# A change to a kernel

A Trainium2 kernel in raw Bass. Each change is traced through the code before it is run; then its result is given, and at the end why.

## The inputs

The reference program's inputs, by name, type and shape:

~~~text
L0_attn_x: float32 [2, 1024, 512]
L0_attn_wq: float32 [512, 512]
L0_attn_bq: float32 [512]
L0_attn_wk: float32 [512, 512]
L0_attn_bk: float32 [512]
L0_attn_wv: float32 [512, 512]
L0_attn_bv: float32 [512]
L0_attn_wo: float32 [512, 512]
L0_attn_bo: float32 [512]
L0_ffn_W_router: float32 [512, 8]
L0_ffn_W_gate: float32 [512, 1376]
L0_ffn_W_up: float32 [512, 1376]
L0_ffn_W_down: float32 [1376, 512]
L0_ffn_sA_gate: float32 [512, 8]
L0_ffn_sB_gate: float32 [8, 1376]
L0_ffn_sA_up: float32 [512, 8]
L0_ffn_sB_up: float32 [8, 1376]
L0_ffn_sA_down: float32 [1376, 8]
L0_ffn_sB_down: float32 [8, 512]
L0_ffn_A_gate: float32 [8, 512, 8]
L0_ffn_B_gate: float32 [8, 8, 1376]
L0_ffn_A_up: float32 [8, 512, 8]
L0_ffn_B_up: float32 [8, 8, 1376]
L0_ffn_A_down: float32 [8, 1376, 8]
L0_ffn_B_down: float32 [8, 8, 512]
L0_ffn_expert_bias: float32 [8]
~~~

## The kernel

This version passes the check below. Parts that the changes do not touch are left out, as marked.

~~~python
import math
from contextlib import ExitStack
import concourse.bass as bass
from concourse import mybir
ALU = mybir.AluOpType
ACT = mybir.ActivationFunctionType
F32 = mybir.dt.float32
F32R = mybir.dt.float32r
P = 128
BATCH, SEQ, D = 2, 1024, 512
TOK = BATCH * SEQ
KD = D // P
TILES = TOK // P
TB = SEQ // P
GT = 4
GN = GT * P
GROUPS = TOK // GN
GB = GROUPS // BATCH
HEADS, DK = 16, 32
E, R = 8, 8
TOP_K = 2
ER = E * R
DFF = 1376
FC = -(-DFF // P)
NZ = 2 * ER + 2 * R + E
AUG = P + 1
UPW = 2 * KD * P
UPB = 2 * 2 * P
UPC = UPW + UPB
DNC = D + ER + R
SH = ER
SL = ER + R
SH2 = 96
EPS_LN, EPS = 1e-5, 1e-8
RSCALE = 1.0 / R
STAGE2_LOADS = 8
WO_HALF = {TILES - 2: (0, 1), TILES - 1: (2, 3)}
ROUTE_STEPS = 10
INPUTS = {
    "x": (TOK, D), "wkT": (P, KD, D), "wvT": (P, KD, D), "wqT": (P, KD, D), "woT": (P, KD, D),
    "bk": (1, D), "bv": (1, D), "bo": (1, D), "bq": (P, KD), "a_all": (P, KD, NZ), "ebias": (1, E),
    "ffn_up": (P, FC, UPC), "ffn_dn": (P, FC, DNC), "b_dn": (P, 2, D),
    "ident": (P, P), "headmask": (P, P), "headcol": (P, KD, HEADS), "headrow": (P, KD, P), "earlier": (1, E, E),
}
def program(nc, dram, out, scr_x, scr_z, scr_att):
    ctx = ExitStack()
    with ctx:
        def sem(name):
            return ctx.enter_context(nc.semaphore(name))
        def sb(name, shape, dt=F32):
            return ctx.enter_context(nc.sbuf_tensor(name, shape, dt))
        ident = sb("ident_sb", [P, P])
        wtok = sb("wtok", [P, TILES, E])
        bdn = sb("bdn", [P, 2, D], F32R)
        dn_raw = sb("dn_raw", [P, FC, DNC])
        kvacc = sb("kvacc", [P, BATCH, KD, AUG])
        bo_b = sb("bo_b", [P, D])
        bq_c = sb("bq_c", [P, KD])
        nbq = sb("nbq", [P, KD])
        place = [-(-nc.sbuf_base // 32) * 32]
        def at(name, shape, dt=F32):
            size = 4 * math.prod(shape[1:])
            t = nc.alloc_sbuf_tensor_at(name, shape, dt, offset=place[0])
            place[0] += -(-size // 32) * 32
            assert place[0] <= nc.sbuf_usable_end, (name, place[0])
            return t
# ... lines 67 to 69 left out
        LATE = -(-2 * KD * D // UPC)
# ... lines 71 to 74 left out
        place[0] = base
        x3 = at("x3", [P, GT, 2, KD, P], F32R)
        m_h = at("m_h", [P, BATCH, KD, D], F32R)
        wq_at = place[0]
        wq_h = at("wq_h", [P, KD, D], F32R)
        wq_l = at("wq_l", [P, KD, D], F32R)
        qexp = at("qexp", [P, 2, GN])
        den = qexp[:, 0, :]
        m_l_at = place[0]
        m_l = at("m_l", [P, BATCH, KD, D], F32R)
        ksel = at("ksel", [P, BATCH, KD, HEADS])
        hrow = at("hrow", [P, KD, P], F32R)
        qf_at = place[0]
        qf = at("qf", [P, KD, GN])
        qn_h = at("qn_h", [P, KD, GN], F32R)
        qn_l = at("qn_l", [P, KD, GN], F32R)
        end_at = place[0]
        kcur = at("kcur", [P, KD, HEADS])
        rr = at("rr", [P, GN], F32R)
        x3r = at("x3r", [P, GT, D])
        place[0] = m_l_at
        w_raw = at("w_raw", [P, 2, KD, D])
        raw_end = place[0]
        place[0] = end_at
        hmask = at("hmask", [P, P])
        hcol = at("hcol", [P, KD, HEADS])
        hrow_raw = at("hrow_raw", [P, KD, P])
        bdn_raw = at("bdn_raw", [P, 2, D])
        bv_b = at("bv_b", [P, D])
        place[0] = base
        wk_h = at("wk_h", [P, KD, D], F32R)
        wk_l = at("wk_l", [P, KD, D], F32R)
        wv_h = at("wv_h", [P, KD, D], F32R)
        wv_l = at("wv_l", [P, KD, D], F32R)
        a_h = at("a_h", [P, KD, NZ], F32R)
        a_l = at("a_l", [P, KD, NZ], F32R)
        a_raw = at("a_raw", [P, KD, NZ])
        xt = at("xt", [P, 2, 2, KD, P], F32R)
        xt_h, xt_l = xt[:, :, 0], xt[:, :, 1]
        bk_b = at("bk_b", [P, D])
        xn = at("xn", [P, D])
        assert place[0] <= m_l_at
        place[0] = raw_end
        kexp = at("kexp", [P, D])
        assert place[0] <= qf_at
        place[0] = qf_at
        kf = at("kf", [P, 2, D])
        vf = at("vf", [P, 2, KD, AUG])
        stage2_at = place[0]
        kvm = at("kvm", [P, BATCH, KD, P])
        kvt_h = at("kvt_h", [P, KD, P], F32R)
        kvt_l = at("kvt_l", [P, KD, P], F32R)
        place[0] = stage2_at
        xin = at("xin", [P, 2, D])
        kb = at("kb", [P, D])
        krelu = at("krelu", [P, D])
        stats = at("stats", [P, 6])
        mv = at("mv", [P, 2])
        vare = at("vare", [P, 1])
        rstd = at("rstd", [P, 1])
        mhalf = at("mhalf", [P, 1])
        epsln, one, minus, eps, lora_rank = (at(n, [P, 1]) for n in ("epsln", "one", "minus", "eps", "lora_rank"))
        spare = at("spare", [P, 1])
        eb_b = at("eb_b", [P, E])
        earlier = at("earlier_sb", [P, E, E])
        zraw = at("zraw", [P, NZ])
        rexp = at("rexp", [P, E])
        rden1 = at("rden1", [P, E])
# ... lines 143 to 146 left out
        rank = at("rank", [P, E])
        sel = at("sel", [P, E])
        ssum = at("ssum", [P, 4])
        zf = at("zf", [P, 2, ER])
        zs = at("zs", [P, 2, R])
        zst = at("zst", [P, 2, 2, P], F32R)
        zt = at("zt", [P, 2 * 2, P], F32R)
        assert place[0] <= end_at, (place[0], end_at)
        place[0] = base
        x4 = at("x4", [P, 2, GT, 2, KD, P], F32R)
        assert place[0] <= wq_at
        up_h = at("up_h", [P, 2, UPC], F32R)
        up_l = at("up_l", [P, 2, UPW], F32R)
        assert place[0] <= m_l_at, (place[0], m_l_at)
        z4 = at("z4", [P, GT, 2 * 2, P], F32R)
        assert place[0] <= m_l_at + 4 * KD * D
        dn_h = at("dn_h", [P, 2, DNC], F32R)
        dn_l = at("dn_l", [P, 2, DNC], F32R)
        place[0] = max(place[0], qf_at)
        silu = at("silu", [P, GN])
        hf = at("hf", [P, GN])
        hid_h = at("hid_h", [P, 2, GN], F32R)
        hid_l = at("hid_l", [P, 2, GN], F32R)
        res = at("res", [P, GT, D])
        zdc = at("zdc", [ER + R, GN])
        zdf = at("zdf", [P, GT, ER])
        zds = at("zds", [P, GT, R])
        zdst = at("zdst", [P, GT, 2, P], F32R)
        zdt = at("zdt", [P, 2, GT, P], F32R)
        bank = [ctx.enter_context(nc.psum_tensor(f"bank{i}", [P, 512], F32)) for i in range(2)]
        pair = ctx.enter_context(nc.psum_tensor("bank23", [P, 2, 512], F32))
        bank += [pair[:, 0, :], pair[:, 1, :]]
        bank += [ctx.enter_context(nc.psum_tensor(f"bank{i}", [P, 512], F32)) for i in range(4, 8)]
        ps_kvt, ps_m = bank[7], [[bank[4], bank[5]] * 2, [bank[3], bank[7], bank[6], bank[1]]]
        ps_xt, ps_k, ps_kv, ps_v, ps_z, ps_zt = bank[0], bank[1], pair, bank[4], bank[5], bank[6]
        ps_q, ps_den, ps_exp, ps_att = [bank[0], bank[1]], bank[2], [bank[4], bank[5]], [bank[6], bank[7]]
        ps_out, ps_zd, ps_g, ps_u, ps_t = bank[0:4], bank[4], bank[5], bank[6], bank[7]
        consts_in = sem("consts_in")
        ident_in = sem("ident_in")
        wk_in = sem("wk_in")
        wv_in = sem("wv_in")
        a_in = sem("a_in")
        bn_done = sem("bn_done")
        rr_clear = sem("rr_clear")
        dene_done = sem("dene_done")
        late_clear = sem("late_clear")
        wseth_done = sem("wseth_done")
        wsetl_done = sem("wsetl_done")
        xin_in = [sem("xin_even"), sem("xin_odd")]
        ln_stats = sem("ln_stats")
        ln_rstd = sem("ln_rstd")
        ln_done = sem("ln_done")
        xt_ready = sem("xt_ready")
        xth_done = sem("xth_done")
        xtl_done = sem("xtl_done")
        k_ready = sem("k_ready")
        kb_done = sem("kb_done")
        kexp_done = sem("kexp_done")
        kf_done = sem("kf_done")
        v_ready = sem("v_ready")
        vf_done = sem("vf_done")
        z_ready = sem("z_ready")
        zraw_done = sem("zraw_done")
        rexp_done = sem("rexp_done")
        zf_done = sem("zf_done")
        zhi_done = sem("zhi_done")
        zst_done = sem("zst_done")
        kv_ready = sem("kv_ready")
        kvacc_done = sem("kvacc_done")
        zt_ready = sem("zt_ready")
        zt_done = sem("zt_done")
        scr_xd = [sem("scr_x_even"), sem("scr_x_odd")]
        scr_zd = sem("scr_zd")
        route_step = sem("route_step")
        rden1_done = sem("rden1_done")
        score_done = sem("score_done")
        ahead_done = sem("ahead_done")
        rank_done = sem("rank_done")
        sel_done = sem("sel_done")
        route_done = sem("route_done")
        krelu_done = sem("krelu_done")
        vare_done = sem("vare_done")
        s2_in = sem("s2_in")
        ksel_done = sem("ksel_done")
        nbq_done = sem("nbq_done")
        up_in = sem("up_in")
        dn_in = sem("dn_in")
        kvm_done = sem("kvm_done")
        kvt_ready = sem("kvt_ready")
        kvt_h_done = sem("kvt_h_done")
        kvt_l_done = sem("kvt_l_done")
        m_ready = sem("m_ready")
        m_h_done = sem("m_h_done")
        m_l_done = sem("m_l_done")
# ... lines 241 to 292 left out
        out_done = sem("out_done")
        def wait(eng, s, value):
            if not isinstance(value, int) or value > 0:
                eng.wait_ge(s, value)
        def tiles(eng, body):
            body(0, 0, 0)
            body(1, 0, 1)
            with eng.Fori(0, TILES // 2 - 2) as p:
                body(2 * p + 2, p + 1, 0)
                body(2 * p + 3, p + 1, 1)
            for t in range(TILES - 2, TILES):
                body(t, t // 2, t % 2)
        def behind(t, n):
            return not isinstance(t, int) or t >= n
        def ahead(t, n):
            return not isinstance(t, int) or t + n < TILES
        block = ctx.enter_context(nc.Block())
        @block.sync
        def _(sp):
            def load_x(t, s):
                sp.dma_start(xin[:, s, :], dram["x"][bass.ds(t * P, P), :]).then_inc(xin_in[s], 16)
# ... lines 314 to 317 left out
            sp.dma_start(w_raw[:, 1], dram["wvT"]).then_inc(wv_in, 16)
            sp.dma_start(a_raw[:], dram["a_all"]).then_inc(a_in, 16)
            sp.wait_ge(ln_done, 1)
            load_x(2, 0)
            def x3_load(g):
                sp.dma_start(x3[:].rearrange("p t i k n -> p t (i k n)").bitcast(F32), scr_x[:, bass.ds(g * GT, GT)]
                             ).then_inc(x3_in, 16)
            def store_z(t):
                sp.wait_ge(zt_done, t + 1)
                sp.dma_start(scr_z[:, bass.ds(t, 1)], zt[:].rearrange("p (o k) n -> p o (k n)", o=1).bitcast(F32)
                             ).then_inc(scr_zd, 16)
            def stage1(t, s, more=True):
                if more:
                    sp.wait_ge(ln_done, t + 2)
                    load_x(t + 3, 1 - s)
                sp.wait_ge(xtl_done, t + 1)
                sp.dma_start(scr_x[:, bass.ds(t, 1)], xt[:, s:s + 1].rearrange("p o i k n -> p o (i k n)").bitcast(F32)
                             ).then_inc(scr_xd[s], 16)
# ... lines 336 to 338 left out
            for dst, name in ((bv_b, "bv"), (bo_b, "bo")):
                sp.dma_start(dst[:], dram[name].to_broadcast([P, D])).then_inc(s2_in, 16)
            sp.wait_ge(wsetl_done, 2 * KD)
            sp.dma_start(w_raw[:, 0], dram["woT"]).then_inc(s2_in, 16)
            sp.dma_start(w_raw[:, 1], dram["wqT"]).then_inc(s2_in, 16)
            def load_ffn(c):
                sp.dma_start(up_raw[:, bass.ds(c, 1)], dram["ffn_up"][:, bass.ds(c, 1)]).then_inc(up_in, 16)
                sp.dma_start(dn_raw[:, bass.ds(c, 1)], dram["ffn_dn"][:, bass.ds(c, 1)]).then_inc(dn_in, 16)
# ... lines 347 to 364 left out
            def x4_load(g):
                sp.dma_start(x4[:, bass.ds(g % 2, 1)].rearrange("p o t i k n -> p (o t) (i k n)").bitcast(F32),
                             scr_x[:, bass.ds(g * GT, GT)]).then_inc(x4_in, 16)
            def z4_load(g):
                sp.dma_start(z4[:].rearrange("p t k n -> p t (k n)").bitcast(F32), scr_z[:, bass.ds(g * GT, GT)]
                             ).then_inc(z4_in, 16)
            def x3r_load(t, s):
                sp.dma_start(x3r[:, s, :], dram["x"][bass.ds(t * P, P), :]).then_inc(x3r_in[s], 16)
            def att_store(g, more):
                for j in range(GT):
                    t = g * GT + j
                    sp.wait_ge(att_done, t + 1)
                    sp.dma_start(scr_att[bass.ds(t * P, P), :], x3r[:, j, :]).then_inc(att_out, 16)
                if more:
                    sp.wait_ge(att_out, 16 * GT * (g + 1))
                    for j in range(GT):
                        x3r_load((g + 1) * GT + j, j)
# ... lines 382 to 400 left out
            def res_load(g):
                sp.dma_start(res[:], scr_att[bass.ds(g * GN, GN), :].rearrange("(j p) n -> p j n", p=P)).then_inc(res_in, 16)
            def store(g):
                for j in range(GT):
                    sp.wait_ge(o_done, g * GT + j + 1)
                    sp.dma_start(out[bass.ds((g * GT + j) * P, P), :], res[:, j, :]).then_inc(out_done, 16)
# ... lines 407 to 419 left out
        def _(pool):
# ... lines 421 to 423 left out
            nc.gpsimd.memset(zst[:].bitcast(F32), 0.0)
            nc.gpsimd.memset(vf[:, :, :, P:AUG], 1.0)
            nc.gpsimd.memset(mhalf[:], -0.5).then_inc(vare_done, 1)
            pool.wait_ge(vare_done, 1)
            def rstd_of(t):
                pool.wait_ge(ln_stats, t + 1)
                nc.gpsimd.tensor_tensor(vare[:], mv[:, 1:2], epsln[:], ALU.add).then_inc(vare_done, 1)
                pool.wait_ge(vare_done, t + 2)
                nc.gpsimd.tensor_tensor(rstd[:], vare[:], mhalf[:], ALU.pow).then_inc(ln_rstd, 1)
            tt = nc.gpsimd.tensor_tensor
            def links(t):
                done = 0
                def link(ins):
                    nonlocal done
                    done += 1
                    ins.then_inc(route_step, 1)
                    pool.wait_ge(route_step, t * ROUTE_STEPS + done)
                return link
# ... lines 442 to 472 left out
            def key_sums(g):
                wait(pool, den_ready, g)
                nc.gpsimd.tensor_copy(kcur[:], ksel[:, bass.ds(g // GB, 1)].rearrange("p o k n -> p (o k) n")
                                      ).then_inc(kcur_done, 1)
            def residual(g):
                for j in range(GT):
                    pool.wait_ge(x3r_in[j], 16 * (g + 1))
                    nc.gpsimd.tensor_tensor(x3r[:, j, :], x3r[:, j, :], bo_b[:], ALU.add).then_inc(xbo_done, 1)
            pool.wait_ge(bdn_done, 1)
            pool.wait_ge(ksel_done, BATCH)
            def normalised_lo(g):
                for c in range(KD):
                    pool.wait_ge(qnh_done, g * KD + c + 1)
                    tt(qn_l[:, c, :], qf[:, c, :], qn_h[:, c, :].bitcast(F32), ALU.subtract).then_inc(qnl_done, 1)
# ... lines 487 to 495 left out
        def _(act):
            def round_to(dst, src):
                return nc.scalar.activation(dst, src, ACT.Copy)
            def shared_cols(st):
                return st[:, :, 1, SH:].rearrange("p a (b c) -> p a b c", c=32)[:, :, :, 0:R]
            def tokens_hi(t, s, uses):
                act.wait_ge(xt_ready, t + 1)
                wait(act, scr_xd[s], 16 * uses)
                round_to(xt_h[:, s].rearrange("p k n -> p (k n)"), ps_xt[:]).then_inc(xth_done, 1)
            def lora_hi(t):
                act.wait_ge(zf_done, t + 1)
                round_to(zst[:, :, :, 0:ER], zf[:].unsqueeze(2).to_broadcast([P, 2, 2, ER]))
                round_to(shared_cols(zst), zs[:].unsqueeze(2).to_broadcast([P, 2, 2, R])).then_inc(zhi_done, 1)
            def lora_out(t):
                act.wait_ge(zt_ready, t + 1)
                act.wait_ge(scr_zd, 16 * (t + 1))
                round_to(zt[:].rearrange("p k n -> p (k n)"), ps_zt[:]).then_inc(zt_done, 1)
            def stage1(t, half, s):
                first = isinstance(t, int) and t == 0
                if first:
                    tokens_hi(1, 1, 0)
                if isinstance(t, int) and t in WO_HALF:
                    act.wait_ge(s2_in, 16 * STAGE2_LOADS)
                    for k in WO_HALF[t]:
                        round_to(wo_h[:, k], w_raw[:, 0, k]).then_inc(woh_done, 1)
                act.wait_ge(kb_done, t + 1)
                nc.scalar.activation(krelu[:], kb[:], ACT.Relu, scale=-1.0).then_inc(krelu_done, 1)
                act.wait_ge(krelu_done, t + 1)
                wait(act, kf_done, t)
                nc.scalar.activation(kexp[:], krelu[:], ACT.Exp, scale=-1.0).then_inc(kexp_done, 1)
                if ahead(t, 1) and not first:
                    tokens_hi(t + 1, 1 - s, half + s)
                if behind(t, 2):
                    lora_out(t - 2)
                act.wait_ge(v_ready, t + 1)
                round_to(vf[:, s, :, 0:P], ps_v[:].rearrange("p (k n) -> p k n", n=P)).then_inc(vf_done, 1)
                if behind(t, 1):
                    lora_hi(t - 1)
                act.wait_ge(zraw_done, t + 1)
                nc.scalar.activation(rexp[:], zraw[:, NZ - E:], ACT.Exp, scale=-1.0).then_inc(rexp_done, 1)
            act.sem_inc(scr_zd, 16)
            act.wait_ge(wk_in, 16)
            for k in range(KD):
                round_to(wk_h[:, k], w_raw[:, 0, k]).then_inc(wseth_done, 1)
                if k == 0:
                    tokens_hi(0, 0, 0)
            act.wait_ge(wv_in, 16)
            for k in range(KD):
                round_to(wv_h[:, k], w_raw[:, 1, k]).then_inc(wseth_done, 1)
            act.wait_ge(a_in, 16)
            round_to(a_h[:], a_raw[:]).then_inc(wseth_done, 1)
            tiles(act, stage1)
            def kvt_hi(b):
                act.wait_ge(kvt_ready, b + 1)
                wait(act, m_ready, b * KD)
                round_to(kvt_h[:].rearrange("p k n -> p (k n)"), ps_kvt[:]).then_inc(kvt_h_done, 1)
            def m_hi(b, cs):
                for c in cs:
                    act.wait_ge(m_ready, b * KD + c + 1)
                    round_to(m_h[:, b, c], ps_m[b][c][:]).then_inc(m_h_done, 1)
            kvt_hi(0)
            act.wait_ge(z_ready, TILES)
            for s in range(2):
                act.wait_ge(scr_xd[s], 16 * TILES // 2)
            for k in range(KD):
                round_to(wq_h[:, k], w_raw[:, 1, k]).then_inc(wqh_done, 1)
            lora_out(TILES - 2)
            def queries(g, cs=range(KD)):
                for c in cs:
                    n = g * KD + c
                    act.wait_ge(q_ready, n + 1)
                    wait(act, q_done, n - 1)
                    nc.scalar.activation(qexp[:, c % 2, :], ps_q[c % 2][:], ACT.Relu, scale=-1.0,
                                         bias=nbq[:, c:c + 1]).then_inc(qrelu_done, 1)
                    act.wait_ge(qrelu_done, n + 1)
                    nc.scalar.activation(qexp[:, c % 2, :], qexp[:, c % 2, :], ACT.Exp, scale=-1.0).then_inc(qexp_done, 1)
            def normalised(g, more=True):
                act.wait_ge(rden_done, g + 1)
                round_to(rr[0:HEADS, :], den[0:HEADS, :]).then_inc(rrh_done, 1)
                wait(act, att_ready, g * GT)
                for c in range(KD):
                    if c == 2 and more:
                        queries(g + 1, (0,))
                    act.wait_ge(qn_done, g * KD + c + 1)
                    round_to(qn_h[:, c, :], qf[:, c, :]).then_inc(qnh_done, 1)
            def split_up(c, s, through):
                act.wait_ge(u_ready, through + 1)
                round_to(up_h[:, s, :], up_raw[:, bass.ds(c, 1), :].rearrange("p o n -> p (o n)")).then_inc(uph_done, 1)
            m_hi(0, (0, 1))
            round_to(hrow[:], hrow_raw[:]).then_inc(hrow_done, 1)
            act.wait_ge(nbq_done, 1)
            queries(0, (0,))
            m_hi(0, (2, 3))
            round_to(bdn[:], bdn_raw[:]).then_inc(bdnh_done, 1)
            kvt_hi(1)
            queries(0, (1,))
# ... lines 592 to 606 left out
            def split_dn(c, s, through):
                act.wait_ge(d_done, through + 1)
                round_to(dn_h[:, s, :], dn_raw[:, bass.ds(c, 1), :].rearrange("p o n -> p (o n)")).then_inc(dnh_done, 1)
            def chunk(n, c, s, first=False, last=False, before=None):
                start = isinstance(n, int) and n == 0
                if not last and not start:
                    split_up(c + 1, 1 - s, n)
                if not start:
                    split_dn(c, s, n if first else n - 1)
                    act.wait_ge(h_done, n + 1)
                act.wait_ge(g_ready, n + 1)
                nc.scalar.activation(silu[:], ps_g[:], ACT.Silu).then_inc(silu_done, 1)
                if start:
                    act.wait_ge(att_done, TILES)
                    split_dn(c, s, 0)
                if before is not None:
                    stack_hi(before)
                act.wait_ge(h_done, n + 2)
                round_to(hid_h[:, s, :], hf[:]).then_inc(hidh_done, 1)
                if last:
                    split_up(0, 0, n + 1)
            def lora_copy(g):
                act.wait_ge(zd_ready, g + 1)
                round_to(zdc[:], ps_zd[0:ER + R, :]).then_inc(zdc_done, 1)
            def stack_hi(g):
                act.wait_ge(zdf_done, g + 1)
                round_to(zdst[:, :, :, 0:ER], zdf[:].unsqueeze(2).to_broadcast([P, GT, 2, ER]))
                round_to(shared_cols(zdst), zds[:].unsqueeze(2).to_broadcast([P, GT, 2, R])).then_inc(zdh_done, 1)
            def stack_out(g):
                act.wait_ge(zdt_ready, g + 1)
                round_to(zdt[:, 0].rearrange("p k n -> p (k n)"), ps_t[:])
                round_to(zdt[:, 1].rearrange("p k n -> p (k n)"), ps_zd[:]).then_inc(zdt_done, 1)
            def group(g, before=None):
                n = g * FC
                if before is not None:
                    lora_copy(before)
                chunk(n, 0, 0, first=True, before=before)
                if before is not None:
                    stack_out(before)
                chunk(n + 1, 1, 1)
                with act.Fori(0, (FC - 3) // 2) as i:
                    chunk(n + 2 * i + 2, 2 * i + 2, 0)
                    chunk(n + 2 * i + 3, 2 * i + 3, 1)
                chunk(n + FC - 1, FC - 1, 0, last=True)
# ... lines 651 to 662 left out
        def _(dve):
            def sub(dst, a, b):
                return nc.vector.tensor_tensor(dst, a, b.bitcast(F32), ALU.subtract)
            def stats_of(t, s, uses):
                dve.wait_ge(xin_in[s], 16 * (uses + 1))
                nc.vector.bn_stats(stats[:], xin[:, s, :]).then_inc(bn_done, 1)
                dve.wait_ge(bn_done, t + 1)
                wait(dve, ln_done, t)
                nc.vector.memset(spare[:], 0.0)
                nc.vector.bn_aggr(mv[:], stats[:]).then_inc(ln_stats, 1)
            def normalise(t, s):
                dve.wait_ge(ln_rstd, t + 1)
                wait(dve, xt_ready, t)
                nc.vector.tensor_scalar(xn[:], xin[:, s, :], mv[:, 0:1], rstd[:], ALU.subtract, ALU.mult
                                        ).then_inc(ln_done, 1)
            def tokens_lo(t, s):
                dve.wait_ge(xth_done, t + 1)
                sub(xt_l[:, s].rearrange("p k n -> p (k n)"), ps_xt[:], xt_h[:, s].rearrange("p k n -> p (k n)")
                    ).then_inc(xtl_done, 1)
            def key_values(t, pair):
                dve.wait_ge(kv_ready, t + 1)
                acc = kvacc[:, bass.ds(pair // (TB // 2), 1)].rearrange("p o (a b) n -> p (o a) (b n)", b=2)
                nc.vector.tensor_tensor(acc, acc, ps_kv[:, :, 0:2 * AUG], ALU.add).then_inc(kvacc_done, 1)
                dve.wait_ge(kvacc_done, pair + 2)
            def stack_lo(st, zf_, zs_):
                sub(st[:, :, 0, ER:2 * ER], zf_[:], st[:, :, 0, 0:ER])
                return sub(st[:, :, 1, SL:SL + R], zs_[:], st[:, :, 1, SH:SH + R])
            def compare(t):
                dve.wait_ge(rden1_done, t + 1)
                nc.vector.reciprocal(score[:], rden1[:]).then_inc(score_done, 1)
                dve.wait_ge(score_done, 2 * t + 1)
                nc.vector.tensor_tensor(biased[:], score[:], eb_b[:], ALU.add).then_inc(score_done, 1)
                dve.wait_ge(score_done, 2 * t + 2)
                other = biased[:].unsqueeze(1).to_broadcast([P, E, E])
                own = biased[:].unsqueeze(2).to_broadcast([P, E, E])
                nc.vector.tensor_tensor(gt[:], other, own, ALU.is_gt)
                nc.vector.tensor_tensor(eq[:], other, own, ALU.is_equal).then_inc(ahead_done, 1)
            def select(t):
                dve.wait_ge(rank_done, t + 1)
                nc.vector.scalar_tensor_tensor(sel[:], rank[:], float(TOP_K), score[:], ALU.is_lt, ALU.mult
                                               ).then_inc(sel_done, 1)
            def lora_weighted(t):
                dve.wait_ge(route_done, t + 1)
                nc.vector.tensor_scalar(zs[:], zraw[:, 2 * ER:2 * ER + 2 * R].rearrange("p (a r) -> p a r", a=2),
                                        RSCALE, None, ALU.mult)
                weight = wtok[:, bass.ds(t, 1), :].unsqueeze(3).to_broadcast([P, 1, E, R])
                for a in range(2):
                    last = nc.vector.tensor_tensor(
                        zf[:, a:a + 1].rearrange("p a (e r) -> p a e r", e=E),
                        zraw[:, a * ER:(a + 1) * ER].rearrange("p (a e r) -> p a e r", a=1, e=E), weight, ALU.mult)
                last.then_inc(zf_done, 1)
            def lora_lo(t):
                dve.wait_ge(zf_done, t + 1)
                dve.wait_ge(zhi_done, t + 1)
                stack_lo(zst, zf, zs).then_inc(zst_done, 1)
            def stage1(t, half, s):
                first = isinstance(t, int) and t == 0
                if not first:
                    compare(t - 1)
                    select(t - 1)
                dve.wait_ge(k_ready, t + 1)
                nc.vector.tensor_tensor(kb[:], ps_k[:], bk_b[:], ALU.add).then_inc(kb_done, 1)
                if first:
                    tokens_lo(1, 1)
                if ahead(t, 2):
                    stats_of(t + 2, s, half + 1)
                else:
                    for k in WO_HALF[t]:
                        dve.wait_ge(woh_done, k + 1)
                        sub(wo_l[:, k], w_raw[:, 0, k], wo_h[:, k]).then_inc(wol_done, 1)
                dve.wait_ge(kexp_done, t + 1)
                nc.vector.scalar_tensor_tensor(kf[:, s, :], kb[:], 0.0, kexp[:], ALU.max, ALU.add).then_inc(kf_done, 1)
                if ahead(t, 1) and not first:
                    tokens_lo(t + 1, 1 - s)
                if isinstance(t, int) and t == TILES - 2:
                    heads_of(0)
                if not first:
                    lora_weighted(t - 1)
                if ahead(t, 2):
                    normalise(t + 2, s)
                if not first:
                    lora_lo(t - 1)
                dve.wait_ge(z_ready, t + 1)
                nc.vector.tensor_copy(zraw[:], ps_z[:, 0:NZ]).then_inc(zraw_done, 1)
                if s == 0 and not first:
                    key_values(t - 1, half - 1)
            stats_of(0, 0, 0)
            normalise(0, 0)
            for k in range(KD):
                dve.wait_ge(wseth_done, k + 1)
                sub(wk_l[:, k], w_raw[:, 0, k], wk_h[:, k]).then_inc(wsetl_done, 1)
                if k == 0:
                    tokens_lo(0, 0)
            stats_of(1, 1, 0)
            for k in range(KD):
                dve.wait_ge(wseth_done, KD + k + 1)
                sub(wv_l[:, k], w_raw[:, 1, k], wv_h[:, k]).then_inc(wsetl_done, 1)
                if k == 1:
                    normalise(1, 1)
            dve.wait_ge(wseth_done, 2 * KD + 1)
            sub(a_l[:], a_raw[:], a_h[:]).then_inc(wsetl_done, 1)
            dve.sem_inc(kvacc_done, 1)
            dve.wait_ge(consts_in, 64)
            def heads_of(b):
                for c in range(KD):
                    nc.vector.scalar_tensor_tensor(kvm[:, b, c, :], bv_b[:, c * P:(c + 1) * P], kvacc[:, b, c, P:AUG],
                                                   kvacc[:, b, c, 0:P], ALU.mult, ALU.add).then_inc(kvb_done, 1)
                dve.wait_ge(kvb_done, (b + 1) * KD)
                nc.vector.tensor_tensor(kvm[:, b], kvm[:, b], hmask[:].unsqueeze(1).to_broadcast([P, KD, P]),
                                        ALU.mult).then_inc(kvm_done, 1)
            nc.vector.tensor_scalar(nbq[:], bq_c[:], -1.0, None, ALU.mult).then_inc(nbq_done, 1)
            tiles(dve, stage1)
            def kvt_lo(b):
                dve.wait_ge(kvt_h_done, b + 1)
                sub(kvt_l[:].rearrange("p k n -> p (k n)"), ps_kvt[:], kvt_h[:].rearrange("p k n -> p (k n)")
                    ).then_inc(kvt_l_done, 1)
            def m_lo(b, cs):
                for c in cs:
                    dve.wait_ge(m_h_done, b * KD + c + 1)
                    sub(m_l[:, b, c], ps_m[b][c][:], m_h[:, b, c]).then_inc(m_l_done, 1)
            def queries(g, cs=range(KD)):
                for c in cs:
                    n = g * KD + c
                    dve.wait_ge(qrelu_done, n + 1)
                    wait(dve, qnl_done, n - KD + 1)
                    nc.vector.tensor_scalar(qf[:, c, :], ps_q[c % 2][:], bq_c[:, c:c + 1], 0.0, ALU.add, ALU.max
                                            ).then_inc(qmax_done, 1)
                    dve.wait_ge(qmax_done, n + 1)
                    dve.wait_ge(qexp_done, n + 1)
                    nc.vector.tensor_tensor(qf[:, c, :], qf[:, c, :], qexp[:, c % 2, :], ALU.add).then_inc(q_done, 1)
            def attention(g, js, banks=ps_att):
                for j in js:
                    t = g * GT + j
                    dve.wait_ge(att_ready, t + 1)
                    dve.wait_ge(xbo_done, t + 1)
                    nc.vector.tensor_tensor(x3r[:, j, :], x3r[:, j, :], banks[j % 2][:], ALU.add
                                            ).then_inc(att_done, 1)
            def group(g, first=False, then=None):
                if not first:
                    queries(g, (1, 2, 3))
                    attention(g - 1, (0, 1))
                if then is not None:
                    then()
                dve.wait_ge(den_ready, g + 1)
                nc.vector.tensor_scalar(den[0:HEADS, :], ps_den[0:HEADS, :], EPS, None, ALU.add).then_inc(dene_done, 1)
                dve.wait_ge(dene_done, g + 1)
                nc.vector.reciprocal(den[0:HEADS, :], den[0:HEADS, :]).then_inc(rden_done, 1)
                dve.wait_ge(rden_done, g + 1)
                dve.wait_ge(rrh_done, g + 1)
                sub(rr[DK:DK + HEADS, :], den[0:HEADS, :], rr[0:HEADS, :]).then_inc(rr_done, 1)
                if first:
                    dve.wait_ge(scr_zd, 16 * (TILES + 1))
                else:
                    attention(g - 1, (2, 3))
                def scaled(c):
                    dve.wait_ge(exp_ready, g * KD + c + 1)
                    nc.vector.tensor_tensor(qf[:, c, :], qf[:, c, :], ps_exp[c % 2][:], ALU.mult).then_inc(qn_done, 1)
                for c in range(KD):
                    if c == 2 and first:
                        m_lo(1, (2, 3))
                    if c == 3 and then is None:
                        queries(g + 1, (0,))
                    scaled(c)
            kvt_lo(0)
            key_values(TILES - 1, TILES // 2 - 1)
            for k in range(KD):
                dve.wait_ge(wqh_done, k + 1)
                sub(wq_l[:, k], w_raw[:, 1, k], wq_h[:, k]).then_inc(wql_done, 1)
            m_lo(0, (0, 1))
            heads_of(1)
# ... lines 833 to 844 left out
            for r0, r1 in ((0, ER), (SH2, P)):
                last = sub(bdn[r0:r1, 1], bdn_raw[r0:r1, 1], bdn[r0:r1, 1])
            last.then_inc(bdn_done, 1)
            queries(0, (2, 3))
# ... lines 849 to 855 left out
            def split_up(c, s, nth):
                raw = up_raw[:, bass.ds(c, 1), :].rearrange("p o n -> p (o n)")
                dve.wait_ge(uph_done, nth)
                sub(up_l[:, s, :], raw[:, 0:UPW], up_h[:, s, 0:UPW])
                for r0, r1 in ((0, ER), (SH2, P)):
                    rows = up_h[r0:r1, s, UPW:].rearrange("p (a b n) -> p a b n", a=2, b=2)[:, :, 1]
                    last = sub(rows, raw[r0:r1, UPW:].rearrange("p (a b n) -> p a b n", a=2, b=2)[:, :, 1], rows)
                last.then_inc(upl_done, 1)
            def split_dn(c, s, nth):
                dve.wait_ge(dnh_done, nth)
                sub(dn_l[:, s, :], dn_raw[:, bass.ds(c, 1), :].rearrange("p o n -> p (o n)"), dn_h[:, s, :]
                    ).then_inc(dnl_done, 1)
            def chunk(n, c, s, last=False, due=None):
                start = isinstance(n, int) and n == 0
                if not last and not start:
                    split_up(c + 1, 1 - s, n + 2)
                split_dn(c, s, n + 1)
                if due is not None:
                    due()
                dve.wait_ge(silu_done, n + 2)
# ... lines 876 to 879 left out
                dve.wait_ge(hidh_done, n + 2)
                sub(hid_l[:, s, :], hf[:], hid_h[:, s, :]).then_inc(hidl_done, 1)
                if last:
                    split_up(0, 0, n + 2)
            def lora_rows(g):
                dve.wait_ge(zdr_ready, g + 1)
                zd = ps_t[:, 0:GT * (ER + R)].rearrange("p (j n) -> p j n", j=GT)
                nc.vector.tensor_scalar(zds[:], zd[:, :, ER:], RSCALE, None, ALU.mult)
                nc.vector.tensor_tensor(zdf[:].rearrange("p j (e r) -> p j e r", e=E),
                                        zd[:, :, 0:ER].rearrange("p j (e r) -> p j e r", e=E),
                                        wtok[:, bass.ds(g * GT, GT), :].unsqueeze(3).to_broadcast([P, GT, E, R]),
                                        ALU.mult).then_inc(zdf_done, 1)
                dve.wait_ge(zdf_done, g + 1)
                dve.wait_ge(zdh_done, g + 1)
                stack_lo(zdst, zdf, zds).then_inc(zdst_done, 1)
            def results(g):
                dve.wait_ge(res_in, 16 * (g + 1))
                for j in range(GT):
                    dve.wait_ge(o_ready, g * GT + j + 1)
                    nc.vector.tensor_tensor(res[:, j, :], res[:, j, :], ps_out[j][:], ALU.add).then_inc(o_done, 1)
            def late_group(g, before=None):
                n = g * FC
                chunk(n, 0, 0, due=None if before is None else lambda: lora_rows(before))
                if before is None:
                    dve.wait_ge(att_out, 16 * TILES)
                    nc.vector.memset(zdst[:].bitcast(F32), 0.0).then_inc(late_clear, 1)
                    dve.wait_ge(late_clear, 1)
                chunk(n + 1, 1, 1, due=None if before is None else lambda: results(before))
                with dve.Fori(0, (FC - 3) // 2) as i:
                    chunk(n + 2 * i + 2, 2 * i + 2, 0)
                    chunk(n + 2 * i + 3, 2 * i + 3, 1)
                chunk(n + FC - 1, FC - 1, 0, last=True)
# ... lines 912 to 923 left out
        def _(pe):
            def product(dst, lhs, rhs, start, stop, **kw):
                (lh, ll), (rh, rl) = lhs, rhs
                nc.tensor.matmul(dst, lh, rh, start=start, stop=False, **kw)
                nc.tensor.matmul(dst, lh, rl, start=False, stop=False, **kw)
                return nc.tensor.matmul(dst, ll, rh, start=False, stop=stop, **kw)
            def tile_of(dst, s, wh, wl, split_before=None):
                for k in range(KD):
                    if split_before is not None:
                        pe.wait_ge(wsetl_done, split_before + k + 1)
                    last = product(dst, (xt_h[:, s, k, :], xt_l[:, s, k, :]), (wh[:, k, :], wl[:, k, :]),
                                   k == 0, k == KD - 1)
                return last
            def transpose_tokens(t):
                pe.wait_ge(ln_done, t + 1)
                wait(pe, xtl_done, t)
                for k in range(KD):
                    last = nc.tensor.transpose(ps_xt[:, k * P:(k + 1) * P], xn[:, k * P:(k + 1) * P], ident[:])
                last.then_inc(xt_ready, 1)
            def keys_by_values(t, pair, s):
                pe.wait_ge(kf_done, t + 1)
                pe.wait_ge(vf_done, t + 1)
                if s == 0:
                    pe.wait_ge(kvacc_done, pair + 1)
                for c in range(KD):
                    last = nc.tensor.matmul(ps_kv[:, c // 2, (c % 2) * AUG:(c % 2 + 1) * AUG],
                                            kf[:, s, c * P:(c + 1) * P], vf[:, s, c, :],
                                            start=(s == 0 and c % 2 == 0), stop=(s == 1), skip_group_check=True)
                last.then_inc(kv_ready, 1)
            def lora_transposed(t):
                pe.wait_ge(zst_done, t + 1)
                for k in range(4):
                    last = nc.tensor.transpose(ps_zt[:, k * P:(k + 1) * P], zst[:, k // 2, k % 2, :].bitcast(F32), ident[:])
                last.then_inc(zt_ready, 1)
            def stage1(t, half, s):
                first = isinstance(t, int) and t == 0
                pe.wait_ge(xtl_done, t + 1)
                wait(pe, kb_done, t)
                tile_of(ps_k[:], s, wk_h, wk_l, split_before=0 if first else None).then_inc(k_ready, 1)
                if ahead(t, 1) and not first:
                    transpose_tokens(t + 1)
                if behind(t, 2):
                    lora_transposed(t - 2)
                wait(pe, vf_done, t)
                tile_of(ps_v[:], s, wv_h, wv_l, split_before=KD if first else None).then_inc(v_ready, 1)
                if first:
                    transpose_tokens(1)
                wait(pe, zraw_done, t)
                if first:
                    pe.wait_ge(wsetl_done, 2 * KD + 1)
                tile_of(ps_z[:, 0:NZ], s, a_h, a_l).then_inc(z_ready, 1)
                if not first:
                    keys_by_values(t - 1, half - 1 + s, 1 - s)
            pe.sem_inc(u_ready, 1)
            pe.sem_inc(d_done, 1)
            def keep_busy(dst, n):
                for _ in range(n):
                    nc.tensor.matmul(dst[:, 0:P], ident[:], ident[:], start=True, stop=True)
            pe.wait_ge(ident_in, 16)
            keep_busy(ps_t, 5)
            transpose_tokens(0)
            keep_busy(ps_t, 4)
            tiles(pe, stage1)
            def kv_transposed(b):
                pe.wait_ge(kvm_done, b + 1)
                wait(pe, kvt_l_done, b)
                for c in range(KD):
                    last = nc.tensor.transpose(ps_kvt[:, c * P:(c + 1) * P], kvm[:, b, c, :], ident[:])
                last.then_inc(kvt_ready, 1)
            def m_of(b, cs):
                pe.wait_ge(kvt_l_done, b + 1)
                pe.wait_ge(wol_done, KD)
                for c in cs:
                    if b == 0:
                        wait(pe, m_l_done, c - 1)
                    product(ps_m[b][c][:], (kvt_h[:, c, :], kvt_l[:, c, :]), (wo_h[:, c, :], wo_l[:, c, :]),
                            True, True).then_inc(m_ready, 1)
            kv_transposed(0)
            keys_by_values(TILES - 1, TILES // 2 - 1, 1)
            lora_transposed(TILES - 2)
            def queries(g, cs=range(KD), first=False):
                if 0 in cs:
                    pe.wait_ge(x3_in, 16 * (g + 1))
                for c in cs:
                    wait(pe, qmax_done, g * KD + c - 1)
                    for k in range(KD):
                        if first:
# ... lines 1011 to 1016 left out
            def denominators(g):
                pe.wait_ge(kcur_done, g + 1)
                pe.wait_ge(q_done, (g + 1) * KD)
                wait(pe, rden_done, g)
                for c in range(KD):
                    last = nc.tensor.matmul(ps_den[0:HEADS, :], kcur[:, c, :], qf[:, c, :], start=(c == 0), stop=(c == KD - 1))
                last.then_inc(den_ready, 1)
            def expand(g, cs):
                pe.wait_ge(rr_done, g + 1)
                for c in cs:
                    wait(pe, qn_done, g * KD + c - 1)
                    nc.tensor.matmul(ps_exp[c % 2][:], hrow[:, c, :], rr[:], start=True, stop=True).then_inc(exp_ready, 1)
            def attention(g, js, banks=ps_att):
                pe.wait_ge(qnl_done, (g + 1) * KD)
                for j in js:
                    t = g * GT + j
                    if j >= 2:
                        pe.wait_ge(att_done, t - 1)
                    for c in range(KD):
                        rhs = [m[:, bass.ds(g // GB, 1), c, :].rearrange("p o n -> p (o n)") for m in (m_h, m_l)]
                        cols = slice(j * P, (j + 1) * P)
                        last = product(banks[j % 2][:], (qn_h[:, c, cols], qn_l[:, c, cols]), rhs, c == 0, c == KD - 1)
                    last.then_inc(att_ready, 1)
            pe.wait_ge(vf_done, TILES)
            pe.wait_ge(zraw_done, TILES)
            m_of(0, (0, 1))
            pe.wait_ge(kb_done, TILES)
# ... lines 1044 to 1051 left out
            m_of(1, (2, 3))
            keep_busy(bank[0], 20)
            pe.wait_ge(hrow_done, 1)
            expand(0, (0, 1))
# ... lines 1056 to 1058 left out
            def group3(g, more=True):
                queries(g, (1, 2, 3))
                attention(g - 1, (0, 1))
                denominators(g)
                attention(g - 1, (2, 3))
                expand(g, (0, 1))
                if more:
                    queries(g + 1, (0,))
                    expand(g, (2, 3))
# ... lines 1068 to 1088 left out
            def gate_up(g, n, s):
                gate_or_up(g, n, s, 0)
                gate_or_up(g, n, s, 1)
            def down(g, n, s, first=False, last=False):
                def lora_down(first, last):
                    for i, (h, w) in enumerate(((hid_h, dn_h), (hid_h, dn_l), (hid_l, dn_h))):
                        d = nc.tensor.matmul(ps_zd[0:ER + R, :], w[:, s, D:], h[:, s, :], start=(first and i == 0),
                                             stop=(last and i == 2), skip_group_check=True)
                    return d
                pe.wait_ge(dnl_done, n + 1)
                pe.wait_ge(hidl_done, n + 2)
                if first:
                    wait(pe, o_done, g * GT)
                if last:
                    lora_down(first, last).then_inc(zd_ready, 1)
# ... lines 1104 to 1111 left out
            def lora_rows(g):
                pe.wait_ge(zdc_done, g + 1)
                for j in range(GT):
                    last = nc.tensor.transpose(ps_t[:, j * (ER + R):(j + 1) * (ER + R)], zdc[:, j * P:(j + 1) * P],
                                               ident[0:ER + R, 0:ER + R])
                last.then_inc(zdr_ready, 1)
            def lora_stack(g):
                pe.wait_ge(zdst_done, g + 1)
                for b, dst in enumerate((ps_t, ps_zd)):
                    for j in range(GT):
                        last = nc.tensor.transpose(dst[:, j * P:(j + 1) * P], zdst[:, j, b, :].bitcast(F32), ident[:])
                last.then_inc(zdt_ready, 1)
            def lora_add(g):
                pe.wait_ge(zdt_done, g + 1)
                for j in range(GT):
                    for b in range(2):
                        last = nc.tensor.matmul(ps_out[j][:], zdt[:, b, j, :], bdn[:, b, :], start=False, stop=(b == 1),
                                                skip_group_check=True)
                    last.then_inc(o_ready, 1)
            def group(g, before=None):
                n = g * FC
                if before is None:
                    gate_or_up(g, n, 0, 1, first=True)
                    expand(GROUPS - 1, (2, 3))
                    gate_or_up(g, n, 0, 0)
                    attention(GROUPS - 1, range(GT), ps_q)
                    pe.wait_ge(att_done, TILES)
                else:
                    gate_or_up(g, n, 0, 0, first=True)
                    lora_rows(before)
                    gate_or_up(g, n, 0, 1)
                if before is not None:
                    lora_stack(before)
                gate_or_up(g, n + 1, 1, 0)
                if before is not None:
                    lora_add(before)
                gate_or_up(g, n + 1, 1, 1)
# ... lines 1149 to 1166 left out
def kernel(**inputs):
# ... lines 1168 to 1173 left out
    def chunked(w):
        return np.ascontiguousarray(w.reshape(-1, P, w.shape[1]).transpose(1, 0, 2))
    def padded(w, rows, cols):
        full = np.zeros((rows, cols), f32)
        full[:w.shape[0], :w.shape[1]] = w
        return full
    def experts_in(a):
        return a.transpose(1, 0, 2).reshape(a.shape[1], ER)
    def experts_out(b):
        return b.reshape(ER, b.shape[2])
    def blocks(b, shared):
        full = np.zeros((P, 2, b.shape[1]), f32)
        full[0:ER, 0] = full[ER:2 * ER, 0] = full[0:ER, 1] = b
        full[SH:SH + R, 1] = full[SL:SL + R, 1] = full[SH2:SH2 + R, 1] = shared
        return full
    wide = FC * P
    ffn_up = np.zeros((P, FC, UPC), f32)
    for a, side in enumerate(("gate", "up")):
        w = chunked(padded(given[f"W_{side}"], D, wide)).reshape(P, KD, FC, P).transpose(0, 2, 1, 3)
        ffn_up[:, :, a * KD * P:(a + 1) * KD * P] = w.reshape(P, FC, KD * P)
        b = blocks(padded(experts_out(given[f"B_{side}"]), ER, wide), padded(given[f"sB_{side}"], R, wide))
        b = b.reshape(P, 2, FC, P).transpose(0, 2, 1, 3).reshape(P, FC, 2 * P)
        ffn_up[:, :, UPW + a * 2 * P:UPW + (a + 1) * 2 * P] = b
# ... lines 1197 to 1205 left out
    arrays = {
# ... lines 1207 to 1211 left out
        "a_all": chunked(a_all), "ebias": given["expert_bias"].reshape(1, E),
        "ffn_up": ffn_up, "ffn_dn": chunked(padded(ffn_dn, wide, DNC)),
        "b_dn": blocks(experts_out(given["B_down"]), given["sB_down"]),
        "ident": np.eye(P, dtype=f32), "headmask": np.kron(np.eye(P // DK, dtype=f32), np.ones((DK, DK), f32)),
# ... lines 1216 to 1220 left out
    for name, shape in INPUTS.items():
        feeds[f"in_{name}"] = np.ascontiguousarray(arrays[name])
        assert feeds[f"in_{name}"].shape == shape
        dram[name] = nc.dram_tensor(f"in_{name}", shape, F32, kind="ExternalInput").ap()
    out = nc.dram_tensor("out_0", (TOK, D), F32, kind="ExternalOutput").ap()
    scr_x = nc.dram_tensor("scr_x", (P, TILES, 2 * KD * P), F32, kind="Internal").ap()
    scr_z = nc.dram_tensor("scr_z", (P, TILES, 4 * P), F32, kind="Internal").ap()
    scr_att = nc.dram_tensor("scr_att", (TOK, D), F32, kind="Internal").ap()
# ... lines 1229 to 1232 left out
~~~

## The check

Each version is built for the chip and then run in the instruction-level simulator with its race detector on. The run must end, and the outputs must be finite and agree with the reference within bounds. A version can fail by a data race, a semaphore race, a deadlock, NaN or inf, wrong values, a read of memory that it has not written, or a refusal by the build. The simulator fills memory that was never written with NaN and refuses most reads of bytes that still belong to an earlier tile.

## Change 1, to the kernel above

~~~diff
--- before.py
+++ after.py
@@ -23,6 +23,8 @@
 DFF = 1376
 FC = -(-DFF // P)
 NZ = 2 * ER + 2 * R + E
+NV = D + NZ
+VA = 3 * P
 AUG = P + 1
 UPW = 2 * KD * P
 UPB = 2 * 2 * P
@@ -104,10 +106,10 @@
         place[0] = base
         wk_h = at("wk_h", [P, KD, D], F32R)
         wk_l = at("wk_l", [P, KD, D], F32R)
-        wv_h = at("wv_h", [P, KD, D], F32R)
-        wv_l = at("wv_l", [P, KD, D], F32R)
-        a_h = at("a_h", [P, KD, NZ], F32R)
-        a_l = at("a_l", [P, KD, NZ], F32R)
+        va_h = at("va_h", [P, KD, NV], F32R)
+        va_l = at("va_l", [P, KD, NV], F32R)
+        wv_h, wv_l = va_h[:, :, 0:D], va_l[:, :, 0:D]
+        a_h, a_l = va_h[:, :, D:], va_l[:, :, D:]
         a_raw = at("a_raw", [P, KD, NZ])
         xt = at("xt", [P, 2, 2, KD, P], F32R)
         xt_h, xt_l = xt[:, :, 0], xt[:, :, 1]
@@ -178,7 +180,9 @@
         bank += [pair[:, 0, :], pair[:, 1, :]]
         bank += [ctx.enter_context(nc.psum_tensor(f"bank{i}", [P, 512], F32)) for i in range(4, 8)]
         ps_kvt, ps_m = bank[7], [[bank[4], bank[5]] * 2, [bank[3], bank[7], bank[6], bank[1]]]
-        ps_xt, ps_k, ps_kv, ps_v, ps_z, ps_zt = bank[0], bank[1], pair, bank[4], bank[5], bank[6]
+        ps_xt, ps_k, ps_kv, ps_zt = bank[0], bank[1], pair, bank[6]
+        ps_va, ps_vz = bank[4][:, 0:VA], bank[5][:, 0:P + NZ]
+        ps_z = bank[5][:, P:P + NZ]
         ps_q, ps_den, ps_exp, ps_att = [bank[0], bank[1]], bank[2], [bank[4], bank[5]], [bank[6], bank[7]]
         ps_out, ps_zd, ps_g, ps_u, ps_t = bank[0:4], bank[4], bank[5], bank[6], bank[7]
         consts_in = sem("consts_in")
@@ -203,9 +207,10 @@
         kb_done = sem("kb_done")
         kexp_done = sem("kexp_done")
         kf_done = sem("kf_done")
-        v_ready = sem("v_ready")
+        va_ready = sem("va_ready")
+        va_done = sem("va_done")
         vf_done = sem("vf_done")
-        z_ready = sem("z_ready")
+        vz_ready = sem("vz_ready")
         zraw_done = sem("zraw_done")
         rexp_done = sem("rexp_done")
         zf_done = sem("zf_done")
@@ -527,11 +532,12 @@
                     tokens_hi(t + 1, 1 - s, half + s)
                 if behind(t, 2):
                     lora_out(t - 2)
-                act.wait_ge(v_ready, t + 1)
-                round_to(vf[:, s, :, 0:P], ps_v[:].rearrange("p (k n) -> p k n", n=P)).then_inc(vf_done, 1)
+                act.wait_ge(va_ready, t + 1)
+                round_to(vf[:, s, 0:KD - 1, 0:P], ps_va.rearrange("p (k n) -> p k n", n=P)).then_inc(va_done, 1)
                 if behind(t, 1):
                     lora_hi(t - 1)
                 act.wait_ge(zraw_done, t + 1)
+                round_to(vf[:, s, KD - 1, 0:P], ps_vz[:, 0:P]).then_inc(vf_done, 1)
                 nc.scalar.activation(rexp[:], zraw[:, NZ - E:], ACT.Exp, scale=-1.0).then_inc(rexp_done, 1)
             act.sem_inc(scr_zd, 16)
             act.wait_ge(wk_in, 16)
@@ -543,7 +549,7 @@
             for k in range(KD):
                 round_to(wv_h[:, k], w_raw[:, 1, k]).then_inc(wseth_done, 1)
             act.wait_ge(a_in, 16)
-            round_to(a_h[:], a_raw[:]).then_inc(wseth_done, 1)
+            round_to(a_h, a_raw[:]).then_inc(wseth_done, 1)
             tiles(act, stage1)
             def kvt_hi(b):
                 act.wait_ge(kvt_ready, b + 1)
@@ -554,7 +560,7 @@
                     act.wait_ge(m_ready, b * KD + c + 1)
                     round_to(m_h[:, b, c], ps_m[b][c][:]).then_inc(m_h_done, 1)
             kvt_hi(0)
-            act.wait_ge(z_ready, TILES)
+            act.wait_ge(vz_ready, TILES)
             for s in range(2):
                 act.wait_ge(scr_xd[s], 16 * TILES // 2)
             for k in range(KD):
@@ -742,8 +748,8 @@
                     normalise(t + 2, s)
                 if not first:
                     lora_lo(t - 1)
-                dve.wait_ge(z_ready, t + 1)
-                nc.vector.tensor_copy(zraw[:], ps_z[:, 0:NZ]).then_inc(zraw_done, 1)
+                dve.wait_ge(vz_ready, t + 1)
+                nc.vector.tensor_copy(zraw[:], ps_z).then_inc(zraw_done, 1)
                 if s == 0 and not first:
                     key_values(t - 1, half - 1)
             stats_of(0, 0, 0)
@@ -760,7 +766,7 @@
                 if k == 1:
                     normalise(1, 1)
             dve.wait_ge(wseth_done, 2 * KD + 1)
-            sub(a_l[:], a_raw[:], a_h[:]).then_inc(wsetl_done, 1)
+            sub(a_l, a_raw[:], a_h).then_inc(wsetl_done, 1)
             dve.sem_inc(kvacc_done, 1)
             dve.wait_ge(consts_in, 64)
             def heads_of(b):
@@ -964,14 +970,15 @@
                     transpose_tokens(t + 1)
                 if behind(t, 2):
                     lora_transposed(t - 2)
-                wait(pe, vf_done, t)
-                tile_of(ps_v[:], s, wv_h, wv_l, split_before=KD if first else None).then_inc(v_ready, 1)
+                wait(pe, va_done, t)
+                tile_of(ps_va, s, va_h[:, :, 0:VA], va_l[:, :, 0:VA], split_before=KD if first else None
+                        ).then_inc(va_ready, 1)
                 if first:
                     transpose_tokens(1)
-                wait(pe, zraw_done, t)
+                wait(pe, vf_done, t)
                 if first:
                     pe.wait_ge(wsetl_done, 2 * KD + 1)
-                tile_of(ps_z[:, 0:NZ], s, a_h, a_l).then_inc(z_ready, 1)
+                tile_of(ps_vz, s, va_h[:, :, VA:], va_l[:, :, VA:]).then_inc(vz_ready, 1)
                 if not first:
                     keys_by_values(t - 1, half - 1 + s, 1 - s)
             pe.sem_inc(u_ready, 1)
~~~

### Trace

1. Hunks in order.
- Constants: NV = D + NZ, VA = 3 * P. With ER = 64 and R = 8, NZ = 128 + 16 + 8 = 152, so NV = 664 and VA = 384.
- SBUF: `wv_h`, `wv_l`, `a_h`, `a_l` become views of `va_h` and `va_l`.
- PSUM: `ps_va` is bank 4 columns 0:384, `ps_vz` is bank 5 columns 0:280, and `ps_z` is bank 5 columns 128:280.
- Semaphores: `v_ready` and `z_ready` become `va_ready` and `vz_ready`; `va_done` is new.
- ACT stage1: three V blocks are copied from bank 4, the fourth from bank 5 after `zraw_done`; `vf_done` moves to that second copy.
- ACT `a_h` rounding and the tail wait; DVE `zraw` copy and `a_l` subtraction.
- PE stage1: two products with new column ranges, gated by `va_done` and `vf_done`.

2. Space and layout. Old: two wv of 4·512·4 = 8192 bytes and two a of 4·152·4 = 2432 bytes, 21248 in all. New: two of 4·664·4 = 10624, also 21248. 2432 and 10624 are multiples of 32, so `a_raw` and everything after it keep their offsets. The asserts see the same numbers.

3. Shapes. `va_h[:, :, VA:]` has 664 − 384 = 280 columns; `ps_vz` has 128 + 152 = 280. Columns 384:512 are V block 3, and 512:664 are the z weights. They land at bank 5 columns 0:128 and 128:280, which are exactly the two slices read. Bank 5 uses 1120 bytes and bank 4 uses 1536, both under 2 KiB. `vf[:, s, 0:KD - 1, 0:P]` is [P, 3, 128], matching the rearranged `ps_va`.

4. Are all bytes of `va` written before their first read? ACT writes `wv_h[:, k]` and then `a_h`; DVE writes `wv_l[:, k]` and `a_l`. The first `ps_va` product waits per k for `wsetl_done` KD + k + 1, 5 to 8. Each of those DVE subtractions waited for the matching `wseth_done`. Columns 0:384 are inside the wv part. The first `ps_vz` product needs wv column block 3 and the a part; `pe.wait_ge(wsetl_done, 2 * KD + 1)`, 9, covers both. The operands stay F32R, and the destination of `round_to` and `sub` keeps dim 0 as the partition with a strided second dim, legal for ACT and DVE. Nothing is left unwritten.

5. Accumulation flags. Each `tile_of` starts once at k == 0 and ends at k == KD − 1. Banks 4 and 5 each hold one group at a time, so the bank-wide clearing of has_written stated by the Trainium skill (PSUM) hits no other open group. V block 3 and z share one group with one start.

6. Bank 4 reuse. At t = 0, `wait(pe, va_done, 0)` emits nothing. At t = 1 the PE needs `va_done` 1, incremented by the ACT copy of tile 0; at t = 8 it needs 8; at t = 15 it needs 15. Each is a read of the prior tile, so write after read is ordered.

7. Bank 5 has two readers now. Could ACT and DVE collide there? ACT reads after `act.wait_ge(zraw_done, t + 1)`, which the DVE copy increments. Could the PE overwrite before DVE has read, since its wait on `zraw_done` is gone? `wait(pe, vf_done, t)` needs the ACT copy of tile t − 1, itself behind `zraw_done` t. Both reads precede the write. ACT also reads only after `vz_ready` t + 1, because the DVE copy waits for it. The three-engine chain closes the collision.

8. Does `vf_done` cover the first three blocks of `vf`? The increment is on the later ACT instruction. For tiles 0 to 14, `keys_by_values(t)` runs at the end of stage1(t + 1), after that stage has waited for `va_done` t + 1, so both copies are explicitly complete. For tile 15 only `vf_done` 16 is waited on. The first copy sits earlier on the ACT queue, with `lora_hi(14)`, a `zraw_done` wait and another ACT instruction between. The Trainium skill (PSUM) calls the ScalarE queue strict FIFO. Completion order of two writes is less directly stated, but `lora_hi` signals two `zst` copies with one `zhi_done`, and `stack_out` likewise; the checker accepts those patterns.

9. Overwriting `vf`: the copies for tile t use slot s last read by `keys_by_values(t − 2)`, issued in PE stage1(t − 1), before the `ps_va` product of tile t. The Trainium skill (TensorE) has matmuls complete in program order, so `va_ready` t + 1 implies the old read is over. `vz_ready` is later still.

10. Deadlock? Tile t, middle trip: PE does k, `ps_va`, then needs `vf_done` t. ACT gives that at the end of stage1(t − 1), needing `zraw_done` t from DVE stage1(t − 1), which needs `vz_ready` t from the previous PE trip. In the current trip, `lora_hi(t − 1)` needs `zf_done` t, from routing of t − 1, which starts with `rexp` right after that same ACT copy. DVE reaches its zraw copy after `zhi_done` t, from ACT before it waits for `zraw_done`. No cycle. On even t, `key_values(t − 1)` follows the zraw copy and waits for a PE product that needs only `vf_done` t. Tile 0 has no lora waits, and its `rexp` is merely later.

11. The tail. `m_of(0, (0, 1))` writes banks 4 and 5 after `vf_done` 16 and `zraw_done` 16; bank 5 is directly covered, and bank 4's reader is the earlier ACT copy of step 8. ACT waits for `vz_ready` 16 before overwriting stage 1 weights with `wq_h`; the vz product remains the last weight reader. `vz_ready` is incremented 16 times, once per tile, as `z_ready` was.

12. Old names: `v_ready`, `z_ready` and `ps_v` have no printed use remaining; the omitted lines cannot be checked for them. `ps_z` keeps its meaning as a slice.

13. Weighing: no printed place yields a fault. The riskiest access is the last tile's use of bank 4 and `vf` blocks 0 to 2 behind `vf_done` alone, closed by the increment sitting on a later ACT instruction in a FIFO queue. For the other tiles `wait(pe, va_done, t)` closes it directly. The expected result is a pass.

Verdict before the run: it passes the check (chance of passing: 88 in 100).

### Result

The version passed the check. It also gave the right result on a Trainium2 chip.

## Why change 1 passed

A near version failed with a data race:

~~~text
PsumBankConflict: PSUM bank conflict (core 0): DVE READ(bank45) and the earlier Activation READ(bank45) both use PSUM bank 5, partitions 0-31, and nothing orders them: the earlier instruction is Activation instruction #14 and engine DVE is only synchronized with Activation instructions through #13.
Prior Instruction I-759 : ACT Activation wait:S[vz_ready]>=1 out=[dt.float32@vf_82_set:[[1032, 128], [129, 4], [1, 128]]] in=[dt.float32@bank45_set+128:[[1024, 128], [1, 512]], 0, 1, 0] func=ActivationFunctionType.Copy  update:S[vf_done]++1
[cut]
~~~

From that version to this one:

~~~diff
--- before.py
+++ after.py
@@ -179,11 +179,8 @@
         pair = ctx.enter_context(nc.psum_tensor("bank23", [P, 2, 512], F32))
         bank += [pair[:, 0, :], pair[:, 1, :]]
-        wide = ctx.enter_context(nc.psum_tensor("bank45", [P, 2, 512], F32))
-        bank += [wide[:, 0, :], wide[:, 1, :]]
-        bank += [ctx.enter_context(nc.psum_tensor(f"bank{i}", [P, 512], F32)) for i in range(6, 8)]
+        bank += [ctx.enter_context(nc.psum_tensor(f"bank{i}", [P, 512], F32)) for i in range(4, 8)]
         ps_kvt, ps_m = bank[7], [[bank[4], bank[5]] * 2, [bank[3], bank[7], bank[6], bank[1]]]
         ps_xt, ps_k, ps_kv, ps_zt = bank[0], bank[1], pair, bank[6]
-        ps_va, ps_vz = bank[4][:, P:512], bank[5][:, 0:P + NZ]
-        ps_v = wide[:].rearrange("p b n -> p (b n)")[:, P:P + D]
+        ps_va, ps_vz = bank[4][:, 0:VA], bank[5][:, 0:P + NZ]
         ps_z = bank[5][:, P:P + NZ]
         ps_q, ps_den, ps_exp, ps_att = [bank[0], bank[1]], bank[2], [bank[4], bank[5]], [bank[6], bank[7]]
@@ -211,4 +208,6 @@
         kexp_done = sem("kexp_done")
         kf_done = sem("kf_done")
+        va_ready = sem("va_ready")
+        va_done = sem("va_done")
         vf_done = sem("vf_done")
         vz_ready = sem("vz_ready")
@@ -534,9 +533,10 @@
                 if behind(t, 2):
                     lora_out(t - 2)
-                act.wait_ge(vz_ready, t + 1)
-                round_to(vf[:, s, :, 0:P], ps_v.rearrange("p (k n) -> p k n", n=P)).then_inc(vf_done, 1)
+                act.wait_ge(va_ready, t + 1)
+                round_to(vf[:, s, 0:KD - 1, 0:P], ps_va.rearrange("p (k n) -> p k n", n=P)).then_inc(va_done, 1)
                 if behind(t, 1):
                     lora_hi(t - 1)
                 act.wait_ge(zraw_done, t + 1)
+                round_to(vf[:, s, KD - 1, 0:P], ps_vz[:, 0:P]).then_inc(vf_done, 1)
                 nc.scalar.activation(rexp[:], zraw[:, NZ - E:], ACT.Exp, scale=-1.0).then_inc(rexp_done, 1)
             act.sem_inc(scr_zd, 16)
@@ -971,9 +971,10 @@
                 if behind(t, 2):
                     lora_transposed(t - 2)
-                wait(pe, vf_done, t)
-                tile_of(ps_va, s, va_h[:, :, 0:VA], va_l[:, :, 0:VA], split_before=KD if first else None)
+                wait(pe, va_done, t)
+                tile_of(ps_va, s, va_h[:, :, 0:VA], va_l[:, :, 0:VA], split_before=KD if first else None
+                        ).then_inc(va_ready, 1)
                 if first:
                     transpose_tokens(1)
-                wait(pe, zraw_done, t)
+                wait(pe, vf_done, t)
                 if first:
                     pe.wait_ge(wsetl_done, 2 * KD + 1)
~~~

The change could most easily have broken at bank 5, which now has two readers on different engines: DVE's `nc.vector.tensor_copy(zraw[:], ps_z)` and ACT's copy of the fourth V block, `ps_vz[:, 0:P]`. The columns are disjoint, but the Trainium skill (PSUM) states that two engines on one bank × quadrant at once collide, reads against reads included.

In the passing version, `act.wait_ge(zraw_done, t + 1)` stands before the bank 5 copy, so DVE's read is complete first. ACT's earlier copy takes only bank 4 and waits on `va_ready`. The PE's next write to bank 5 waits on `vf_done`, which follows both reads.

The near version copied all four blocks in one activation after `act.wait_ge(vz_ready, t + 1)`, the same semaphore that released DVE's copy. At tile 0 nothing ordered the two. The message names that pair: DVE READ and the Activation READ I-759, `wait:S[vz_ready]>=1`, `update:S[vf_done]++1`, both on bank 5. The lines that differ split that copy and put its bank 5 part behind `zraw_done`. The rule comes from the skill page, and the message applies it.

The trace in hindsight. Step 7 decided it: it asked whether ACT and DVE could collide in bank 5 and closed the question with `zraw_done`, then closed the PE overwrite through `vf_done`. The recounts hold: 21248 bytes both ways, 280 columns, and the semaphore values. Two details are wrong without touching the verdict. Step 8 counts another ACT instruction between the two copies of tile 15, but the only ones there are the two inside `lora_hi(14)`. Step 10 says the product behind `key_values(t − 1)` needs only `vf_done` t, but `keys_by_values` also waits for `kf_done` t, which DVE gave in its stage1(t − 1), so no cycle arises. The result settles step 8's doubt for this version in the checker: `vf_done` on the later ACT copy was accepted for the last tile, where `va_done` 16 is not waited on; the chip also gave the right result. Step 8 leaned partly on accepted neighbouring patterns rather than a stated rule. Step 10 relied on routing lines on Pool that are left out, and step 12 on unprinted uses of the old names; the clean build and run settle both.

To carry over. When a repacking of matmul outputs gives one PSUM bank two reading engines, check that a semaphore orders the two reads themselves, even on disjoint columns, and that the next TensorE write waits for both.
